# A change to a kernel

A Trainium2 kernel in raw Bass. Each change is traced through the code before it is run; then its result is given, and at the end why.

## The inputs

The reference program's inputs, by name, type and shape:

~~~text
x: float32 [3125, 128]
src: int32 [53125]
dst: int32 [53125]
edge_attr_128: float32 [53125, 128]
edge_type_32: int32 [53125]
edge_weight1: float32 [53125, 1]
L0_gnn_weight: float32 [8, 128, 128]
L0_gnn_w_comp: float32 [32, 8]
L0_gnn_bias_param: float32 [128]
L1_gnn_eps: float32 [1]
L1_gnn_W1: float32 [128, 256]
L1_gnn_b1: float32 [256]
L1_gnn_gamma: float32 [256]
L1_gnn_beta: float32 [256]
L1_gnn_W2: float32 [256, 128]
L1_gnn_b2: float32 [128]
~~~

## The kernel

This version passes the check below. Parts that the changes do not touch are left out, as marked.

~~~python
from contextlib import ExitStack
import concourse.bass as bass
from concourse import mybir
F32 = mybir.dt.float32
F16 = mybir.dt.float16
BF16 = mybir.dt.bfloat16
I32 = mybir.dt.int32
ALU = mybir.AluOpType
ACT = mybir.ActivationFunctionType
AX_X = mybir.AxisListType.X
AX_XY = mybir.AxisListType.XY
ENGINE = mybir.EngineType
P = 128
WIN = 20
FRONT = 12
SHIFT = 5
BACK = WIN - SHIFT
GROUP = 8
UNIT = 2
RING = 4
PAIR = 2
# ... lines 22 to 27 stand in the diff
BN_EPS = 1e-5
def gnn_resnorm_kernel(nc, x, src, dst, edge_attr, etype, norm, weight, w_comp, bias0,
                       eps, w1, b1, gamma, beta, w2, b2, out):
    N, F = x.shape
    E = src.shape[0]
    B = weight.shape[0]
    R = w_comp.shape[0]
    H = w1.shape[1]
    assert F == P and H == 2 * P and R == 32
    T = -(-E // P)
    U = T // UNIT
    GU = GROUP // UNIT
    COUPLES = U // 2
# ... lines 41 to 43 left out
    GROUPS = T // GROUP
    NP = N + WIN - 1
    WIDE = 125
    WIDES = -(-N // WIDE)
    assert WIDES * WIDE <= NP and 4 * WIDE <= 512
    CHUNKS = N // CHUNK
    REST = N - CHUNKS * CHUNK
    CT = CHUNK // P
    assert CHUNKS % 2 == 0 and 0 < REST <= P
# ... lines 53 to 57 left out
    HIGHS = -(-N // P)
    KEYS = HIGHS * WIN
    FAR = 4096.0
    PAIRS = GROUPS // PAIR
# ... lines 62 to 65 left out
    PU = PAIR * GU
# ... lines 67 to 70 left out
    LOOPED = CHUNKS - 1
# ... lines 72 to 74 left out
    FIRST = [-(-(done_unit(k) + 4) // 2) * 2 for k in range(LOOPED)]
# ... lines 76 to 91 left out
    def plan_runs():
        runs, reached, used = [], [0] * (BLOCKS - 1), {}
        for w in range(COUPLES):
            held = any(first - 2 <= 2 * w + 1 <= first + 15 for first in FIRST)
            ready = sum(2 * w >= first + 16 for first in FIRST)
# ... lines 97 to 110 left out
    RUNS, REACHED = plan_runs()
    NRUNS = len(RUNS)
    RUN_AT = {run[0]: n for n, run in enumerate(RUNS)}
    LAST_RUNS = [(b, REACHED[b] * CT) for b in range(BLOCKS - 1)]
    FILLS = [(b, first, LOOPED * CT) for b, first in LAST_RUNS if first < LOOPED * CT]
    LOAD_ORDER = [b for b, _, _ in FILLS] + [b for b in range(BLOCKS - 1) if REACHED[b] == LOOPED]
    FINALS = FILLS + [(b, LOOPED * CT, HIGHS) for b in range(BLOCKS - 1)] + [(BLOCKS - 1, 0, HIGHS)]
    FINAL_BANKS = (7, 3, 4, 6, 5, 1)
    LATE_CHUNKS = ((CHUNKS - 1, CHUNK), (CHUNKS, REST))
    ALL_CHUNKS = tuple((k, CHUNK) for k in range(CHUNKS)) + ((CHUNKS, REST),)
    OUT_BANKS = (4, 5, 6, 7, 2, 3, 0)
    def run_bank(n):
        return 6 + (RUNS[n][0] + 1) % 2
    def runs_before(w):
        return sum(run[0] < w for run in RUNS)
    def run_uses(n):
        return [m for m in range(n) if RUNS[m][4] == RUNS[n][4]]
    assert HIGHS * SPREAD % GROUP == 0
    adjacency = nc.dram_tensor("adjacency", (P, PAIRS, HIGHS * SPREAD), F16, kind="Internal").ap()
    x1_table = nc.dram_tensor("x1_table", (N, F), F32, kind="Internal").ap()
    with ExitStack() as ctx:
        def sb(name, shape, dt=F32):
            return ctx.enter_context(nc.sbuf_tensor(name, shape, dt))
        def sem(name):
            return ctx.enter_context(nc.semaphore(name))
        attrs = sb("attrs", [P, 2 * GROUP, F])
# ... lines 137 to 139 left out
        def weighted_tiles(s, i):
            lo = s * HALF * B * sum(WIDTHS) + i * HALF * B * WIDTHS[0]
            return weighted_flat[:, lo:lo + HALF * B * WIDTHS[i]].rearrange("p (t b n) -> p t b n", b=B, n=WIDTHS[i])
        rows_a = attrs[0:TQ, :, :].rearrange("p (i q) f -> p i q f", q=4)
        rows_b = weighted_flat[0:TQ, :].rearrange("p (i q f) -> p i q f", q=4, f=F)
# ... lines 145 to 161 left out
        adj_flat = sb("adj_flat", [P, 2 * HIGHS * SPREAD], F16)
        assert 2 * HIGHS * SPREAD >= 20 * P + 2 * T + 32 * TQ
        adj_ring = adj_flat[:, 0:2 * HIGHS * SPREAD].rearrange("p (s n) -> p s n", s=2)
        assert B * WIDE <= B * F
        dst_t = adj_flat[:, 20 * P:20 * P + 2 * T].bitcast(F32)
        quad_hot = adj_flat[:, 0:16 * P].bitcast(BF16).rearrange("p (s e) -> p s e", s=4)
        quad_rows = adj_flat[0:TQ, 20 * P + 2 * T:20 * P + 2 * T + 32 * TQ]
# ... lines 169 to 175 stand in the diff
        etype_hot_flat = sb("etype_hot", [P, 26 * P])
        assert 26 * P >= N and 52 * P >= KEYRING * UNIT * PITCH
        relation_col = sb("relation_col", [P, 1])
        comp_diag = sb("comp_diag", [P, 4, B])
        comp_left = sb("comp_left", [P, 4, B])
# ... lines 181 to 198 left out
        sums_flat = sb("sums_flat", [P, (B + 1) * NP + SPREAD])
        sums = sums_flat[:, 0:(B + 1) * NP].rearrange("p (b n) -> p b n", n=NP)
        key_hot = etype_hot_flat[:, 0:KEYRING * UNIT * PITCH // 2].bitcast(F16).rearrange("p (s t n) -> p s t n", t=UNIT, n=PITCH)
        x1_t = sums[:, B - 1, 0:N]
        gathered_flat = sb("gathered_flat", [P, RING * GROUP * (F + P // 2)])
        gathered = gathered_flat[:, 0:RING * GROUP * F].rearrange("p (t f) -> p t f", f=F)
# ... lines 205 to 211 left out
        OUT_AT = SIDE_AT + SIDES * HIGHS // 2 + 1
# ... lines 213 to 217 left out
        w2_sb = gathered_flat[:, OUT_AT + H:OUT_AT + 2 * H].rearrange("p (j o) -> p j o", j=2)
# ... lines 219 to 228 left out
        out_stage = gathered_flat[:, 0:HIGHS * F].rearrange("p (t f) -> p t f", f=F)
# ... lines 230 to 235 left out
        def x1_part(k, c):
            if k == CHUNKS:
                return sums[:, 2, CHUNK // 2 + c * F // 2:CHUNK // 2 + (c + 1) * F // 2].bitcast(BF16)
            return sums[:, 1 + c // 2, k * CHUNK + c % 2 * (CHUNK // 2):k * CHUNK + (c % 2 + 1) * (CHUNK // 2)].bitcast(BF16)
# ... lines 240 to 250 left out
        def run_buffer(n):
            place, tiles = RUNS[n][4], (RUNS[n][3] - RUNS[n][2]) * CT
            if place >= NEARS + FARS:
                return flat_rows(coef_flat, (place - NEARS - FARS) * RUN_TILES, tiles)
            return sums_rows(place % 2, place // 2 * RUN_WIDTH, tiles)
        def last_buffer(b):
            tiles, place = HIGHS - LAST_RUNS[b][1], LOAD_ORDER.index(b)
            if place < 4:
                return sums_rows(place % 2, 2 * RUN_WIDTH + place // 2 * LAST_WIDTH, tiles)
            if place < 6:
                return flat_rows(coef_flat, (place - 4) * 2 * LAST_WIDTH, tiles)
            if place < 8:
                return sums_rows(place % 2, 0, tiles)
            if place < 11:
                return flat_rows(gathered_flat, (place - 8) * 2 * LAST_WIDTH, tiles)
            return flat_rows(weighted_flat, 0, tiles)
        ROW_TILES = 23
        ROW_REST = BLOCK * (HIGHS - ROW_TILES) * SPREAD // 2
        assert BLOCK * ROW_TILES * SPREAD // 2 <= 26 * P and 2 * CHUNK + ROW_REST <= 2 * GROUP * F
        row_buffer = flat_rows(etype_hot_flat, 0, ROW_TILES)
        row_rest = flat_rows(attrs_flat, 2 * GROUP * F - ROW_REST, HIGHS - ROW_TILES)
        hidden = sums[:, 0:2, 0:N]
        bn_part = sb("bn_part", [P, 2, CHUNKS + 1, 6])
        bn_mv = sb("bn_mv", [P, 2, 2])
        bn_std = sb("bn_std", [P, 2])
        bn_rstd = sb("bn_rstd", [P, 2])
        bn_scale = sb("bn_scale", [P, 2])
        bn_ms = sb("bn_ms", [P, 2])
        bn_shift = sb("bn_shift", [P, 2])
        ln_part = sb("ln_part", [P, 2, CT, 6])
# ... lines 281 to 286 stand in the diff
        def wide_psum(b):
            return psum[:, b // 4, (b % 4) * WIDE:(b % 4 + 1) * WIDE]
        def adj_psum(u):
            return psum[:, 3 + u % 3, 0:KEYS]
        def adj_counts(u):
            return adj_psum(u).rearrange("p (h n) -> p h n", n=WIN)
        def pair_counts(p):
            return adj_ring[:, p % 2, :].rearrange("p (h n) -> p h n", n=SPREAD)
# ... lines 295 to 373 left out
        ln_stats = [sem(f"ln_stats{r}") for r in range(2)]
        ln_var = [sem(f"ln_var{r}") for r in range(2)]
        ln_std_ready = [sem(f"ln_std_ready{r}") for r in range(2)]
        ln_rstd_ready = [sem(f"ln_rstd_ready{r}") for r in range(2)]
# ... lines 378 to 383 left out
        hidden_ready = sem("hidden_ready")
        bn_step = sem("bn_step")
        bn_var = sem("bn_var")
        bn_std_ready = sem("bn_std_ready")
        bn_ready = sem("bn_ready")
# ... lines 389 to 394 stand in the diff
        block = ctx.enter_context(nc.Block())
        def wait_alone(engine, semaphore, value):
            engine.wait_ge(semaphore, value)
            engine.sem_inc(passed, 1)
        def read_flag(engine, which):
# ... lines 400 to 402 left out
        def chunk_pipeline(engine, *stages, order=None):
            def step(k, s):
                for lag in order or range(len(stages)):
                    stage = stages[lag]
                    if stage is None or isinstance(k, int) and not 0 <= k - lag <= CHUNKS:
                        continue
                    rest = isinstance(k, int) and k - lag == CHUNKS
                    stage(k - lag, (s - lag) % 2, REST if rest else CHUNK)
# ... lines 411 to 414 left out
            with engine.Fori(whole // 2, CHUNKS // 2) as i:
                for s in range(2):
                    step(i * 2 + s, s)
            for k in range(CHUNKS, CHUNKS + len(stages)):
                step(k, k % 2)
        def chunk_bank(k):
            return 2 if k == CHUNKS else 0 if k == CHUNKS - 1 else 6
        def tiles_of(n):
# ... lines 423 to 428 stand in the diff
        def _(sp):
            for s in range(2):
                sp.sem_inc(x1_out[s], 16)
            def load_rows(rows, ap, signal, spare=None):
                for lo, hi in ((0, MOST), (MOST, TQ - 1)):
# ... lines 434 to 452 left out
            def rows_of(table, k, n):
                if n == CHUNK:
                    return table[bass.ds(k * CHUNK, CHUNK), :].rearrange("(t p) f -> p t f", p=P)
                return table[k * CHUNK:k * CHUNK + n, :]
            with sp.If(wide < 1):
# ... lines 458 to 466 left out
                def store_adjacency(p):
                    sp.wait_ge(counts_added, (p + 1) * (PU - 1))
                    sp.dma_start(adjacency[:, p:p + 1, :].rearrange("p g n -> p (g n)"),
                                 adj_ring[:, p % 2, :]).then_inc(adj_out[p % 2], 16)
                def load_rows_of_x(k):
# ... lines 472 to 476 left out
                    if k < CHUNKS:
                        sp.dma_start(target.rearrange("p (t f) -> p t f", f=F), rows_of(x, k, CHUNK)).then_inc(rows_back, 16)
                    else:
                        sp.dma_start(target[0:REST, :], rows_of(x, k, REST)).then_inc(rest_back, 16)
# ... lines 481 to 485 left out
                def load_run(n):
                    w, b, first, last, place, step = RUNS[n]
# ... lines 488 to 496 left out
                    sp.dma_start(run_buffer(n), counts_of(b, first * CT, last * CT)).then_inc(run_in[place], 16)
                def last_use(places):
                    return 1 + max(n for n in range(NRUNS) if RUNS[n][4] in places)
                def load_last(b):
                    place = LOAD_ORDER.index(b)
                    stored(b)
                    if place < 4:
                        sp.wait_ge(x1_back, LOOPED)
                        sp.wait_ge(parts_ready, LOOPED)
# ... lines 506 to 533 left out
                sp.wait_ge(counts_mm, U)
# ... lines 535 to 537 left out
            with sp.Else():
# ... lines 539 to 541 left out
                with sp.Fori(0, T - 1) as t:
                    load_attr(t, edge_attr[bass.ds(t * P, P), :])
# ... lines 544 to 550 left out
                def store_x1(i, k, s, n):
                    wait_alone(sp, x1_ready, (k + 2) * CT + len(tiles_of(n)))
# ... lines 553 to 555 left out
                with sp.Fori(0, CHUNKS // 2 - 1) as i:
                    for s in range(2):
                        load_x(i * 2 + s + 2, s, CHUNK)
                        store_x1(i, i * 2 + s, s, CHUNK)
                load_x(CHUNKS, 0, REST)
                for s in range(2):
                    store_x1(CHUNKS // 2 - 1, CHUNKS - 2 + s, s, CHUNK)
                store_x1(CHUNKS // 2, CHUNKS, 0, REST)
# ... lines 564 to 570 stand in the diff
                store_out(k, n)
            sp.wait_ge(out_done, 16 * (CHUNKS + 1))
        @block.gpsimd
        def _(pool):
            nc.gpsimd.memset(ident[:, :], 0.0).then_inc(const_ready, 1)
# ... lines 576 to 592 left out
            def gather_unit(u):
                if u >= RU:
                    pool.wait_ge(sums_mm, (u - RU) // 2 + 1)
                for t in range(u * UNIT, (u + 1) * UNIT):
                    pool.indirect_dma_start(
                        gathered[:, t % (RING * GROUP), :], None, x[:, :],
                        bass.IndirectOffsetOnAxis(src_i[:, t:t + 1], 0)).then_inc(gather_in[u % RU], 16)
# ... lines 600 to 606 left out
            with pool.Else():
                for s in range(RU):
                    pool.wait_ge(gather_in[s], 16 * UNIT)
                for r, table in enumerate((x, x1_table)):
                    if r == 1:
                        pool.wait_ge(x1_out[0], 16 * (CHUNKS // 2 + 2))
                        pool.wait_ge(x1_out[1], 16 * (CHUNKS // 2 + 1))
                    with pool.Fori(0, T) as t:
                        wait_alone(pool, wide_slot[r], t + 1)
                        pool.indirect_dma_start(
                            gathered[:, 0, :], None, table[:, :],
                            bass.IndirectOffsetOnAxis(src_slots[:, 0:1], 0)).then_inc(wide_gather[r], 16)
        @block.scalar
        def _(act):
# ... lines 621 to 639 left out
            act.dma_start(w2_sb, w2.rearrange("(j p) o -> p j o", p=P)).then_inc(weights_in, 16)
            act.wait_ge(low_ready, 1)
            act.wait_ge(turned, 1)
            nc.scalar.activation(key_t[:, :], psum[:, 3, 0:T], ACT.Copy).then_inc(cols_copied, 1)
            nc.scalar.activation(dst_t[:, :], psum[:, 2, 0:T], ACT.Copy).then_inc(cols_copied, 1)
# ... lines 645 to 647 left out
            def zero_adjacency(s, j):
                size = HIGHS * SPREAD // GROUP
# ... lines 650 to 653 left out
            def copy_counts(u):
# ... lines 655 to 660 left out
                counts, target = adj_counts(u), pair_counts(p)
                if j == 0:
                    act.wait_ge(adj_zeroed, p + 1)
                else:
                    act.wait_ge(counts_copied, u)
                    if u > SIDES:
                        act.wait_ge(counts_added, (u - SIDES) - (u - SIDES) // PU)
                act.wait_ge(counts_mm, u + 1)
                if j == 0:
                    nc.scalar.activation(target[:, :, 0:WIN], counts, ACT.Copy).then_inc(counts_copied, 1)
# ... lines 671 to 675 left out
            def keep_agg(k, n):
                act.wait_ge(bases_mm, k + 1)
                nc.scalar.activation(chunk_row(0, k)[:, 0:n], psum[:, chunk_bank(k), 0:n], ACT.Relu,
                                     bias=bias0_col[:, 0:1]).then_inc(agg_kept, 1)
            def chunk_deviations(k, n):
                c, rows = len(tiles_of(n)), min(n, P)
                act.wait_ge(st_var, k * CT + c)
                nc.scalar.activation(ln_std[0:rows, k % 2, 0:c], ln_mv[0:rows, k % 2, 0:c, 1], ACT.Sqrt,
                                     bias=ln_eps_col[0:rows, 0:1]).then_inc(st_std, 1)
# ... lines 685 to 715 left out
            def wide_slots(r):
                for s in range(RU):
                    act.wait_ge(gather_in[s], 16 * UNIT)
                with act.Fori(0, T) as t:
                    act.wait_ge(wide_tile[r], t + 1)
                    nc.scalar.activation(src_slots[:, 0:1], src_i[:, bass.ds(t, 1)], ACT.Copy).then_inc(wide_slot[r], 1)
            def relu_agg(k, s, n):
                act.wait_ge(agg_mm, k + 1)
                act.wait_ge(agg_turned, k + 1)
                nc.scalar.activation(layer_stage[:, s, 0:n], psum[:, s, 0:n], ACT.Relu,
                                     bias=bias0_col[:, 0:1]).then_inc(agg_relu, 1)
            def deviations(r):
                def stage(k, s, n):
                    c, rows = len(tiles_of(n)), min(n, P)
                    act.wait_ge(ln_var[r], k * CT + c)
                    nc.scalar.activation(ln_std[0:rows, s, 0:c], ln_mv[0:rows, s, 0:c, 1], ACT.Sqrt,
                                         bias=ln_eps_col[0:rows, 0:1]).then_inc(ln_std_ready[r], 1)
                return stage
            def keep_x1(k, s, n):
                act.wait_ge(x1_turned, k + 3)
                nc.scalar.activation(x1_t[:, span(k, n)], psum[:, 4 + s, 0:n], ACT.Copy).then_inc(x1_t_ready, 1)
            with act.If(wide > 0):
# ... lines 738 to 740 left out
                chunk_pipeline(act, relu_agg, deviations(0), keep_x1)
                wide_slots(1)
            act.wait_ge(weights_in, 16 * 12)
            def keep_hidden(k, s, n):
                act.wait_ge(hidden_mm, k + 1)
                for j in range(2):
                    nc.scalar.activation(hidden[:, j, span(k, n)], psum[:, 2 * s + j, 0:n], ACT.Identity,
                                         bias=b1_col[:, j:j + 1]).then_inc(hidden_ready, 1)
            chunk_pipeline(act, keep_hidden)
            act.wait_ge(bn_var, 2)
            nc.scalar.activation(bn_std[:, :], bn_mv[:, :, 1], ACT.Sqrt, bias=ln_eps_col[:, 0:1]).then_inc(bn_std_ready, 1)
            act.wait_ge(bn_ready, 1)
            def relu_hidden(k, n):
                for j in range(2):
# ... lines 755 to 766 stand in the diff
            pe.sem_inc(agg_turned, 2)
            def turn(rows, bank):
                turned_rows = psum[:, bank, 0:T].rearrange("p (t q) -> p q t", q=4)
                for q in range(4):
# ... lines 771 to 775 left out
            def spread_quad(k):
                if k >= 2:
                    pe.wait_ge(quad_built, k - 1)
                nc.tensor.matmul(psum[:, 5 + k % 2, 0:4 * P],
# ... lines 780 to 782 left out
            for place, col in ((0, base_col), (U, high_col)):
                unit_rows = psum[0:1, 4, place:place + U].rearrange("p (t h) -> p h t", h=2)
# ... lines 785 to 799 left out
            def coefficient_products(k):
# ... lines 801 to 807 left out
                tiles = psum[:, 7 - c % 2 * 7, k % 2 * 16 * B:(k % 2 + 1) * 16 * B].rearrange("p (j q b) -> p q j b", q=4, b=B)
# ... lines 809 to 821 left out
            def narrow_sums():
# ... lines 823 to 859 left out
                def bases(k, n, first, last):
                    bank = psum[:, chunk_bank(k), 0:n]
                    for b in range(first, last):
                        product = nc.tensor.matmul(bank, w_base[:, b, :], sums[:, b, k * CHUNK:k * CHUNK + n],
                                                   start=(b == 0), stop=(b == B - 1))
                    if last == B:
                        product.then_inc(bases_mm, 1)
                def turn_back(k, n):
                    pe.wait_ge(agg_kept, k + 1)
                    for i, rows in tiles_of(n):
                        last = nc.tensor.transpose(psum[0:rows, chunk_bank(k), i * P:(i + 1) * P],
                                                   chunk_row(0, k)[:, i * P:i * P + rows], ident[:, :])
                    last.then_inc(agg_back, 1)
                def turn_norm(k, n):
                    pe.wait_ge(st_norm, k * CT + len(tiles_of(n)))
                    for i, rows in tiles_of(n):
                        last = nc.tensor.transpose(psum[:, chunk_bank(k), i * P:i * P + rows],
                                                   chunk_row(2, k)[0:rows, i * P:(i + 1) * P], ident[0:rows, 0:rows])
                    last.then_inc(x1_back, 1)
# ... lines 879 to 889 stand in the diff
                    counts = buffer.rearrange("p g (h n) -> p g h n", n=SPREAD)
                    return [(h, counts[:, :, h - at, :]) for h in range(first, last)]
                def run_products(n):
                    w, b, first, last, place, step = RUNS[n]
                    pe.wait_ge(run_in[place], 16 * (len(run_uses(n)) + 1))
                    pe.wait_ge(parts_ready, last)
                    before = [m for m in range(n) if run_bank(m) == run_bank(n)]
                    if before:
                        pe.wait_ge(nbr_added, BLOCK * (before[-1] + 1))
                    if run_bank(n) == 6:
                        pe.wait_ge(x1_kept, sum(start <= 2 * w for start in FIRST))
                    block_products(run_bank(n), tiles_in(run_buffer(n), first * CT, first * CT, last * CT))
                pe.wait_ge(weights_in, 16 * 12)
                for u in range(U):
# ... lines 904 to 906 left out
                    for k in range(LOOPED):
                        step = u - FIRST[k]
                        if step == 0:
                            pe.wait_ge(added, done_unit(k))
                            own_bank = [m for m in range(runs_before(u // 2)) if run_bank(m) == 6]
                            if own_bank:
                                pe.wait_ge(nbr_added, BLOCK * (own_bank[-1] + 1))
# ... lines 914 to 922 left out
                def final_products(n):
                    b, first, last = FINALS[n]
                    bank = FINAL_BANKS[n % len(FINAL_BANKS)]
                    if b < BLOCKS - 1:
                        pe.wait_ge(last_in[LOAD_ORDER.index(b)], 16)
                        tiles = tiles_in(last_buffer(b), LAST_RUNS[b][1], first, last)
                    else:
                        pe.wait_ge(row_in, 16 * 2)
                        tiles = tiles_in(row_buffer, 0, 0, ROW_TILES) + tiles_in(row_rest, ROW_TILES, ROW_TILES, HIGHS)
                    pe.wait_ge(parts_ready, CHUNKS + 1 if last == HIGHS else LOOPED)
                    if n >= len(FINAL_BANKS):
                        pe.wait_ge(nbr_added, BLOCK * (NRUNS + n + 1 - len(FINAL_BANKS)))
                    elif bank < 6:
                        pe.wait_ge(counts_copied, U)
                    else:
                        pe.wait_ge(nbr_added, BLOCK * (1 + max(m for m in range(NRUNS) if run_bank(m) == bank)))
                        pe.wait_ge(x1_kept, LOOPED)
                    block_products(bank, tiles)
                pe.wait_ge(added, U)
# ... lines 942 to 984 left out
            def turn_x1(k, s, n):
                pe.wait_ge(x1_ready, (k + 2) * CT + len(tiles_of(n)))
                pe.wait_ge(x1_t_ready, k + 1)
                for i, rows in tiles_of(n):
                    last = nc.tensor.transpose(psum[:, 4 + s, i * P:i * P + rows], node_stage[0:rows, s, i, :],
# ... lines 990 to 1000 left out
            def into_hidden(k, s, n):
                pe.wait_ge(hidden_ready, k * 2 + 2)
                for j in range(2):
                    last = nc.tensor.matmul(psum[:, 2 * s + j, 0:n], w1_sb[:, j * P:(j + 1) * P],
                                            sums[:, B, span(k, n)], start=True, stop=True)
# ... lines 1006 to 1008 left out
            def x1_into_out(k, n):
                if OUT_BANKS[k] < 4:
                    pe.wait_ge(hidden_ready, 18 if OUT_BANKS[k] < 2 else 16)
                for i, rows in tiles_of(n):
# ... lines 1013 to 1031 stand in the diff
            steps = [0]
            def link(instruction):
                steps[0] += 1
                instruction.then_inc(prep, 1)
                dve.wait_ge(prep, steps[0])
# ... lines 1037 to 1040 left out
            dve.sem_inc(x1_ready, 2 * CT)
# ... lines 1042 to 1047 left out
            nc.vector.tensor_copy(src_i[:, :], psum[:, 0, 0:T]).then_inc(src_i_ready, 1)
# ... lines 1049 to 1051 left out
            nc.vector.scalar_tensor_tensor(low_t[:, :], key_t[:, :].bitcast(I32), -float(P), src_i[:, :], ALU.mult,
                                           ALU.add).then_inc(low_ready, 1)
# ... lines 1054 to 1065 left out
            for i in range(UNIT):
                last = nc.vector.scalar_tensor_tensor(key_rows[:, i::UNIT, :], high_rows[:, i::UNIT, :],
# ... lines 1068 to 1076 left out
            nc.vector.tensor_tensor(comp_parts[:, 2, :], comp_rest, comp_parts[:, 1, :], ALU.subtract).then_inc(comp_split, 1)
# ... lines 1078 to 1090 left out
            def coefficients(c):
                dve.wait_ge(coef_mm, 2 * c + 2)
                nc.vector.tensor_tensor(
# ... lines 1094 to 1096 left out
                    ALU.mult).then_inc(coef_ready, 1)
            def places_hot(g, s):
                for i, n in enumerate(WIDTHS):
                    last = nc.vector.tensor_tensor(
# ... lines 1101 to 1104 left out
            def weight_hot(g, s):
                dve.wait_ge(hot_ready, g + 1)
                for i, n in enumerate(WIDTHS):
                    last = nc.vector.tensor_tensor(
                        weighted_tiles(s % 2, i), hot_tiles(s % 2, i).unsqueeze(2).to_broadcast([P, HALF, B, n]),
                        coef[:, g * GROUP + i:(g + 1) * GROUP:UNIT, :].unsqueeze(3).to_broadcast([P, HALF, B, n]),
                        ALU.mult)
# ... lines 1112 to 1116 left out
            nc.vector.tensor_copy(norm_t[:, :], psum[:, 0, 0:T]).then_inc(norm_ready, 1)
            dve.wait_ge(norm_ready, 1)
            dve.wait_ge(cols_turned, 1)
            link(nc.vector.tensor_copy(unit_row, psum[0:1, 4, 0:U]))
            unit_bases = unit_row.rearrange("p (g j) -> p g j", j=GU)
# ... lines 1122 to 1124 left out
            nc.vector.tensor_tensor(in_pairs(behind), in_pairs(unit_bases),
                                    in_pairs(unit_bases)[:, :, 0:1, 0:1].to_broadcast([1, PAIRS, PAIR, GU]),
                                    ALU.subtract)
            nc.vector.tensor_copy(ahead, unit_bases)
            nc.vector.scalar_tensor_tensor(excess[0], unit_row[:, 1:U], float(1 - WIN), unit_row[:, 0:U - 1],
                                           ALU.add, ALU.subtract)
            nc.vector.tensor_tensor(excess[1], psum[0:1, 4, U:2 * U - 1], unit_row[:, 1:U], ALU.subtract)
# ... lines 1132 to 1137 stand in the diff
            link(nc.vector.tensor_copy(excess[5], psum[0:1, 4, 2 * U:2 * U + 8]))
            link(nc.vector.tensor_reduce(extremes[:, 0:1], excess_row, AX_X, ALU.max))
            nc.vector.tensor_scalar(wide_flag[:, :], extremes[:, 0:1], 0.0, None, ALU.is_gt).then_inc(flag_ready, 1)
            dve.wait_ge(low_ready, 1)
            nc.vector.tensor_copy(rel_t[:, :], psum[:, 1, 0:T]).then_inc(rel_copied, 1)
            def mask_last(*tables):
                dve.wait_ge(rel_copied, 1)
                dve.wait_ge(cols_copied, 2)
                nc.vector.tensor_scalar(own_col[:, :], iota_col[:, :], float(P - FRESH), None, ALU.is_ge).then_inc(masked, 1)
                dve.wait_ge(masked, 1)
                last_cols = [cols[:, T - 1:T] for cols in tables]
                for last_col in last_cols:
                    last = nc.vector.tensor_scalar(last_col, last_col, FAR, own_col[:, 0:1], ALU.add, ALU.mult)
                last.then_inc(masked, 1)
                dve.wait_ge(masked, 2)
                for last_col in last_cols:
                    last = nc.vector.tensor_scalar(last_col, last_col, -FAR, None, ALU.add)
# ... lines 1155 to 1180 left out
            def chunk_residual(k, n):
                c, rows = len(tiles_of(n)), min(n, P)
                node = chunk_row(2, k)[0:rows, 0:c * P]
                if k < CHUNKS:
# ... lines 1185 to 1188 left out
                nc.vector.tensor_tensor(node, psum[0:rows, chunk_bank(k), 0:c * P], chunk_row(1, k)[0:rows, 0:c * P],
                                        ALU.add).then_inc(res_done, 1)
                dve.wait_ge(res_done, k + 1)
                for i, top in tiles_of(n):
                    nc.vector.bn_stats(ln_part[0:top, k % 2, i, :], node[0:top, i * P:(i + 1) * P]).then_inc(st_stats, 1)
                dve.wait_ge(st_stats, k * CT + c)
                for i, top in tiles_of(n):
                    nc.vector.bn_aggr(ln_mv[0:top, k % 2, i, :], ln_part[0:top, k % 2, i, :]).then_inc(st_var, 1)
            def chunk_norm(k, n):
                c, top = len(tiles_of(n)), min(n, P)
                node = chunk_row(2, k)
                dve.wait_ge(st_std, k + 1)
                nc.vector.reciprocal(ln_rstd[0:top, k % 2, 0:c], ln_std[0:top, k % 2, 0:c]).then_inc(st_rstd, 1)
                dve.wait_ge(st_rstd, k + 1)
                for i, rows in tiles_of(n):
                    tile = node[0:rows, i * P:(i + 1) * P]
                    nc.vector.tensor_scalar(tile, tile, ln_mv[0:rows, k % 2, i, 0:1], ln_rstd[0:rows, k % 2, i:i + 1],
                                            ALU.subtract, ALU.mult).then_inc(st_norm, 1)
            def chunk_split(k, n, half):
                c, rows = len(tiles_of(n)), min(n, P)
# ... lines 1209 to 1214 stand in the diff
                    nc.vector.tensor_tensor(rest, x1, part[0], ALU.subtract).then_inc(parts_step, 1)
                else:
                    dve.wait_ge(parts_step, k * 3 + 2)
# ... lines 1218 to 1223 stand in the diff
                nc.vector.scalar_tensor_tensor(total, x1_t[:, k * CHUNK:k * CHUNK + n], one_eps[:, 0:1], total,
                                               ALU.mult, ALU.add).then_inc(own_added, 1)
            def block_bases(b):
                return nc.values_load_multi_w_load_instructions(
                    base_row[0:1, :, 0, :].rearrange("p (g h) j -> p g h j", h=PAIR)[:, b * BLOCK:(b + 1) * BLOCK, 0, 0],
                    engines=(ENGINE.DVE,), min_val=0,
                    max_val=N - 1, skip_runtime_bounds_check_because="bases are node numbers")[1]
# ... lines 1231 to 1240 stand in the diff
                for u in range(KEYRING - 1):
                    keys_hot(u)
                def shared_column(u, share):
                    p = u // PU
                    dve.wait_ge(counts_copied, u + 1)
                    dve.wait_ge(side_ready, u - u // PU)
                    if u % PU > 1:
                        dve.wait_ge(counts_added, u - 1 - u // PU)
                    shared = pair_counts(p)[:, :, bass.ds(share, 1)]
                    nc.vector.tensor_tensor(shared, side[:, u % SIDES, :].unsqueeze(2), shared, ALU.add).then_inc(counts_added, 1)
                waiting = []
                for w in range(COUPLES):
                    g = 2 * w // GU
                    if w % 2 == 0:
# ... lines 1255 to 1257 left out
                        shares = [nc.s_assert_within(place, 0, SPREAD - WIN, skip_runtime_bounds_check_because=
                                                     "the flag says so") for place in places[GU:2 * GU]]
                    if w - 1 in RUN_AT:
                        firsts = block_bases(RUNS[RUN_AT[w - 1]][1])
                    dve.wait_ge(sums_mm, w + 1)
                    if runs_before(w - 1) > runs_before(w - 2):
                        dve.wait_ge(nbr_added, BLOCK * runs_before(w - 1))
                    for k in range(LOOPED):
                        if w == FIRST[k] // 2 + 9:
                            dve.wait_ge(own_added, k + 1)
                    for j in range(2):
                        u = 2 * w + j
                        window = sums[:, :, bass.ds(places[u % GU], WIN)]
                        if u:
                            dve.wait_ge(added, u)
                        nc.vector.tensor_tensor(window, unit_psum(u), window, ALU.add).then_inc(added, 1)
                    for u in (2 * w + KEYRING - 1, 2 * w + KEYRING):
                        if u < U:
                            keys_hot(u)
                    if w - 1 in RUN_AT:
                        n = RUN_AT[w - 1]
                        dve.wait_ge(added, 2 * w + 2)
                        add_block(n, run_bank(n), firsts)
                    for u, share in waiting:
                        if u % PU:
                            shared_column(u, share)
                    waiting = [(2 * w + j, shares[(2 * w + j) % GU]) for j in range(2)]
                    for k in range(LOOPED):
                        if w == FIRST[k] // 2 + 3:
                            chunk_residual(k, CHUNK)
                        if w == FIRST[k] // 2 + 5:
                            chunk_norm(k, CHUNK)
                            chunk_split(k, CHUNK, 0)
                        if w == FIRST[k] // 2 + 6:
                            chunk_split(k, CHUNK, 1)
                        if w == FIRST[k] // 2 + 8:
                            dve.wait_ge(added, 2 * w + 2)
                            dve.wait_ge(nbr_added, BLOCK * runs_before(w))
# ... lines 1296 to 1301 stand in the diff
                for u, share in waiting:
                    if u % PU:
                        shared_column(u, share)
                dve.wait_ge(added, U)
                if COUPLES - 1 in RUN_AT:
                    add_block(NRUNS - 1, run_bank(NRUNS - 1), block_bases(RUNS[-1][1]))
                for k, n in LATE_CHUNKS:
                    chunk_residual(k, n)
                for k, n in LATE_CHUNKS:
# ... lines 1311 to 1313 left out
                for n, (b, first, last) in enumerate(FINALS):
                    if n == len(FILLS):
                        dve.wait_ge(nbr_added, BLOCK * (NRUNS + n))
                        for k, size in LATE_CHUNKS:
                            chunk_own(k, size)
                        dve.wait_ge(own_added, CHUNKS + 1)
# ... lines 1320 to 1322 left out
                dve.wait_ge(nbr_added, BLOCK * (NRUNS + len(FINALS)))
            def bias_x1():
                nc.vector.tensor_scalar(x1_t[:, :], x1_t[:, :], b2_col[:, 0:1], None, ALU.add).then_inc(x1_biased, 1)
            def wide_round(r):
                adds = 2 if r == 0 else 1
                with dve.Fori(0, T) as t:
                    with dve.Fori(0, WIDES) as w:
                        j = t * WIDES + w
                        dve.wait_ge(wide_add[r], j * adds + 1)
                        nc.vector.tensor_scalar(wide_hot_sb[:, :], iota_wide[:, :], wide_starts[:, bass.ds(w, 1)],
                                                dst_t[:, bass.ds(t, 1)], ALU.add, ALU.is_equal).then_inc(wide_hot[r], 1)
                        if r == 0:
                            dve.wait_ge(wide_hot[r], j + 1)
                            nc.vector.tensor_tensor(
                                wide_weighted[:, :, :], wide_hot_sb[:, :].unsqueeze(1).to_broadcast([P, B, WIDE]),
                                coef[:, bass.ds(t, 1), :].rearrange("p t b -> p (t b)").unsqueeze(2)
                                .to_broadcast([P, B, WIDE]), ALU.mult).then_inc(wide_select, 1)
                        dve.wait_ge(wide_mm[r], j + 1)
                        if r == 0:
                            window = sums[:, 0:B, bass.ds(w * WIDE, WIDE)].rearrange("p (h b) n -> p h b n", b=4)
                            nc.vector.tensor_tensor(
                                window, psum[:, 0:B // 4, 0:4 * WIDE].rearrange("p h (b n) -> p h b n", b=4),
                                window, ALU.add).then_inc(wide_add[r], 1)
                        window = sums[:, B, bass.ds(w * WIDE, WIDE)]
                        nc.vector.tensor_tensor(window, wide_psum(B), window, ALU.add).then_inc(wide_add[r], 1)
# ... lines 1348 to 1350 left out
            def statistics(r, k, s, n, source):
                for i, rows in tiles_of(n):
                    nc.vector.bn_stats(ln_part[0:rows, s, i, :], source(i, rows)).then_inc(ln_stats[r], 1)
                wait_alone(dve, ln_stats[r], k * CT + len(tiles_of(n)))
                for i, rows in tiles_of(n):
                    nc.vector.bn_aggr(ln_mv[0:rows, s, i, :], ln_part[0:rows, s, i, :]).then_inc(ln_var[r], 1)
            def normalise(r, k, s, n, source, target, signal):
                c, top = len(tiles_of(n)), min(n, P)
                dve.wait_ge(ln_std_ready[r], k + 1)
                nc.vector.reciprocal(ln_rstd[0:top, s, 0:c], ln_std[0:top, s, 0:c]).then_inc(ln_rstd_ready[r], 1)
                dve.wait_ge(ln_rstd_ready[r], k + 1)
                for i, rows in tiles_of(n):
                    nc.vector.tensor_scalar(target(i, rows), source(i, rows), ln_mv[0:rows, s, i, 0:1],
                                            ln_rstd[0:rows, s, i:i + 1], ALU.subtract, ALU.mult).then_inc(signal, 1)
            def first_residual(k, s, n):
# ... lines 1366 to 1370 left out
                nc.vector.tensor_tensor(node_stage[0:rows, s, 0:c, :],
                                        psum[0:rows, 2 + s, 0:c * P].rearrange("p (t f) -> p t f", f=F),
                                        x_stage[0:rows, s, 0:c, :], ALU.add).then_inc(res_ready[0], 1)
# ... lines 1374 to 1378 left out
            def add_own(k, s, n):
                dve.wait_ge(x1_t_ready, k + 3)
                total = sums[:, B, span(k, n)]
                nc.vector.scalar_tensor_tensor(total, x1_t[:, span(k, n)], one_eps[:, 0:1], total,
                                               ALU.mult, ALU.add).then_inc(own_added, 1)
            dve.wait_ge(weights_in, 16 * 12)
            link(nc.vector.tensor_scalar(one_eps[:, :], eps_col[:, :], 1.0, None, ALU.add))
# ... lines 1386 to 1388 left out
            with dve.Else():
# ... lines 1390 to 1393 left out
                dve.wait_ge(own_added, CHUNKS + 1)
                bias_x1()
                wide_round(1)
            def hidden_stats(k, s, n):
                dve.wait_ge(hidden_ready, k * 2 + 6)
                for j in range(2):
                    nc.vector.bn_stats(bn_part[:, j, bass.ds(k, 1), :].rearrange("p a c -> p (a c)"),
                                       hidden[:, j, span(k, n)]).then_inc(bn_step, 1)
            chunk_pipeline(dve, hidden_stats)
            dve.wait_ge(bn_step, 2 * (CHUNKS + 1))
            for j in range(2):
                nc.vector.bn_aggr(bn_mv[:, j, :], bn_part[:, j, :, :].rearrange("p k c -> p (k c)")).then_inc(bn_var, 1)
            dve.wait_ge(bn_std_ready, 1)
            link(nc.vector.reciprocal(bn_rstd[:, :], bn_std[:, :]))
            link(nc.vector.tensor_tensor(bn_scale[:, :], bn_rstd[:, :], gamma_col[:, :], ALU.mult))
            link(nc.vector.tensor_tensor(bn_ms[:, :], bn_mv[:, :, 0], bn_scale[:, :], ALU.mult))
            nc.vector.tensor_tensor(bn_shift[:, :], beta_col[:, :], bn_ms[:, :], ALU.subtract).then_inc(bn_ready, 1)
# ... lines 1411 to 1421 stand in the diff
                    second_norm(k - 1, CHUNK)
            second_norm(CHUNKS, REST)
_INS = ['x', 'src', 'dst', 'edge_attr_128', 'edge_type_32', 'edge_weight1', 'L0_gnn_weight', 'L0_gnn_w_comp',
        'L0_gnn_bias_param', 'L1_gnn_eps', 'L1_gnn_W1', 'L1_gnn_b1', 'L1_gnn_gamma', 'L1_gnn_beta', 'L1_gnn_W2',
        'L1_gnn_b2']
# ... lines 1427 to 1443 left out
~~~

## The check

Each version is built for the chip and then run in the instruction-level simulator with its race detector on. The run must end, and the outputs must be finite and agree with the reference within bounds. A version can fail by a data race, a semaphore race, a deadlock, NaN or inf, wrong values, a read of memory that it has not written, or a refusal by the build. The simulator fills memory that was never written with NaN and refuses most reads of bytes that still belong to an earlier tile.

## Change 1, to the kernel above

~~~diff
--- before.py
+++ after.py
@@ -22,6 +22,7 @@
 KEYRING = 6
 SLOTS = 4
 SPREAD = 144
+SPAN = 132
 BLOCK = 2
 CHUNK = 512
 LN_EPS = 1e-5
@@ -169,7 +170,7 @@
         etype16_rows = adj_flat[0:TQ, 16 * P:20 * P].rearrange("p (q e) -> p q e", q=4)
         etype_rows = coef_flat[0:TQ, 0:4 * P].bitcast(I32).rearrange("p (q e) -> p q e", q=4)
         unit_row = coef_flat[0:1, 8 * P:8 * P + U]
-        ranges = (U - 1, U - 1, U, U, LOOPED, 8)
+        ranges = (U - 1, U - 1, U, U, LOOPED, 8, PAIRS)
         excess = [coef_flat[0:1, 10 * P + sum(ranges[:i]):10 * P + sum(ranges[:i + 1])] for i in range(len(ranges))]
         excess_row = coef_flat[0:1, 10 * P:10 * P + sum(ranges)]
         assert U <= 2 * P and 10 * P + sum(ranges) <= T * B
@@ -281,6 +282,7 @@
         ln_mv = sb("ln_mv", [P, 2, CT, 2])
         ln_std = sb("ln_std", [P, 2, CT])
         ln_rstd = sb("ln_rstd", [P, 2, CT])
+        ln_shift = sb("ln_shift", [P, 2, CT])
         psum = ctx.enter_context(nc.psum_tensor("psum", [P, 8, 512], F32))
         def unit_psum(u):
             return psum[:, u // 2 % 3, u % 2 * (B + 1) * WIN:(u % 2 + 1) * (B + 1) * WIN].rearrange("p (b n) -> p b n", n=WIN)
@@ -389,6 +391,9 @@
         relu_ready = sem("relu_ready")
         out_mm = sem("out_mm")
         x1_biased = sem("x1_biased")
+        rest_zeroed = sem("rest_zeroed")
+        shift_ready = sem("shift_ready")
+        out_shared = sem("out_shared")
         out_ready = sem("out_ready")
         out_done = sem("out_done")
         passed = sem("passed")
@@ -423,6 +428,8 @@
             return [(i, min(P, n - i * P)) for i in range(-(-n // P))]
         def span(k, n):
             return bass.ds(k * CHUNK, n)
+        def out_count(k):
+            return CT // 2 * (k + 1) if k < CHUNKS else CT // 2 * CHUNKS + 1
         attr_tiles = edge_attr[0:(T - 1) * P, :].rearrange("(t p) f -> p t f", p=P)
         last_edges = slice(E - P, E)
         @block.sync
@@ -564,7 +571,8 @@
                 sp.wait_ge(x1_out[0], 16 * (CHUNKS // 2 + 2))
                 sp.wait_ge(x1_out[1], 16 * (CHUNKS // 2 + 1))
             def store_out(k, n):
-                sp.wait_ge(out_ready, k * CT + len(tiles_of(n)))
+                sp.wait_ge(out_ready, out_count(k))
+                sp.wait_ge(out_shared, CT // 2 * min(k + 1, CHUNKS))
                 sp.dma_start(rows_of(out, k, n), out_stage[:, k * CT:(k + 1) * CT, :] if n == CHUNK
                              else out_stage[0:n, k * CT, :]).then_inc(out_done, 16)
             for k, n in ALL_CHUNKS:
@@ -755,12 +763,20 @@
                     units = hidden[:, j, k * CHUNK:k * CHUNK + n]
                     nc.scalar.activation(units, units, ACT.Relu, bias=bn_shift[:, j:j + 1],
                                          scale=bn_scale[:, j:j + 1]).then_inc(relu_ready, 1)
+            def normalise_shared(k):
+                act.wait_ge(shift_ready, k + 1)
+                for i in range(CT // 2):
+                    nc.scalar.activation(out_stage[:, k * CT + i, :], psum[:, OUT_BANKS[k], i * P:(i + 1) * P], ACT.Identity,
+                                         bias=ln_shift[:, k % 2, i:i + 1],
+                                         scale=ln_rstd[:, k % 2, i:i + 1]).then_inc(out_shared, 1)
+            for k, n in ALL_CHUNKS[0:3]:
+                relu_hidden(k, n)
             for k, n in ALL_CHUNKS:
-                relu_hidden(k, n)
-                if k >= 2:
-                    deviations(1)(k - 2, k % 2, CHUNK)
-            for k, n in LATE_CHUNKS:
                 deviations(1)(k, k % 2, n)
+                if k >= 1:
+                    normalise_shared(k - 1)
+                if k + 3 <= CHUNKS:
+                    relu_hidden(*ALL_CHUNKS[k + 3])
         @block.tensor
         def _(pe):
             pe.sem_inc(x1_turned, 2)
@@ -879,11 +895,10 @@
                 def block_products(bank, tiles):
                     for h, counts in tiles:
                         k, i = h // CT, h % CT
-                        rows = REST if k == CHUNKS else P
                         for c in range(3):
-                            product = nc.tensor.matmul(psum[:, bank, 0:BLOCK * SPREAD],
-                                                       x1_part(k, c)[0:rows, i * F:(i + 1) * F],
-                                                       counts[0:rows, :, :], start=(h == tiles[0][0] and c == 0),
+                            product = nc.tensor.matmul(psum[:, bank, 0:BLOCK * SPAN],
+                                                       x1_part(k, c)[:, i * F:(i + 1) * F],
+                                                       counts[:, :, 0:SPAN], start=(h == tiles[0][0] and c == 0),
                                                        stop=(h == tiles[-1][0] and c == 2))
                     product.then_inc(nbr_mm, 1)
                 def tiles_in(buffer, at, first, last):
@@ -1013,19 +1028,23 @@
                     first = k * CHUNK + i * P
                     nc.tensor.matmul(psum[0:rows, OUT_BANKS[k], i * P:(i + 1) * P], x1_t[:, first:first + rows],
                                      ident[:, :], start=(i == 0), stop=False)
-            pe.wait_ge(x1_biased, 1)
-            for k, n in ALL_CHUNKS:
-                x1_into_out(k, n)
             def into_out(k, n):
                 for j in range(2):
                     pe.wait_ge(relu_ready, 2 * k + j + 1)
                     for i, rows in tiles_of(n):
                         first = k * CHUNK + i * P
-                        last = nc.tensor.matmul(psum[0:rows, OUT_BANKS[k], i * P:(i + 1) * P],
-                                                hidden[:, j, first:first + rows], w2_sb[:, j, :],
-                                                start=False, stop=(j == 1 and (i + 1) * P >= n))
-                last.then_inc(out_mm, 1)
+                        product = nc.tensor.matmul(psum[0:rows, OUT_BANKS[k], i * P:(i + 1) * P],
+                                                   hidden[:, j, first:first + rows], w2_sb[:, j, :],
+                                                   start=False, stop=(j == 1 and (i + 1) * P >= n))
+                        if j == 1:
+                            product.then_inc(out_mm, 1)
+            pe.wait_ge(x1_biased, 1)
+            for k, n in ALL_CHUNKS[0:CHUNKS - 1]:
+                x1_into_out(k, n)
             for k, n in ALL_CHUNKS:
+                if k == 1:
+                    for late in LATE_CHUNKS:
+                        x1_into_out(*late)
                 into_out(k, n)
         @block.vector
         def _(dve):
@@ -1132,6 +1151,8 @@
             link(nc.vector.scalar_tensor_tensor(
                 excess[4], iota_win[0:1, 1:LOOPED + 1], float(CHUNK),
                 unit_row[:, done_unit(0):done_unit(LOOPED - 1) + 1:STRIDE], ALU.mult, ALU.subtract))
+            nc.vector.scalar_tensor_tensor(excess[6], psum[0:1, 4, U + PU - 1:2 * U:PU], float(1 - SPAN),
+                                           unit_row[:, 0:U:PU], ALU.add, ALU.subtract)
             nc.vector.tensor_scalar(in_groups(excess[2]), behind, float(WIN - SPREAD), None, ALU.add)
             nc.vector.tensor_scalar(in_groups(excess[3]), behind, -1.0, None, ALU.mult)
             dve.wait_ge(turned, 1)
@@ -1209,6 +1230,8 @@
                 x1, rest = chunk_row(2, k)[0:rows, 0:c * P], chunk_row(3, k)[0:rows, 0:c * P]
                 part = [x1_part(k, i)[0:rows, 0:c * P] for i in range(3)]
                 if half == 0:
+                    if k == CHUNKS:
+                        dve.wait_ge(rest_zeroed, 1)
                     dve.wait_ge(st_norm, k * CT + c)
                     nc.vector.tensor_scalar(part[0], x1, 1.0, None, ALU.mult).then_inc(parts_step, 1)
                     dve.wait_ge(parts_step, k * 3 + 1)
@@ -1218,6 +1241,8 @@
                     nc.vector.tensor_scalar(part[1], rest, 1.0, None, ALU.mult).then_inc(parts_step, 1)
                     dve.wait_ge(parts_step, k * 3 + 3)
                     nc.vector.tensor_tensor(part[2], rest, part[1], ALU.subtract).then_inc(parts_ready, 1)
+            def zero_rest_parts():
+                nc.vector.memset(sums[:, 2, CHUNK // 2:CHUNK // 2 + 3 * F // 2], 0.0).then_inc(rest_zeroed, 1)
             def chunk_own(k, n):
                 dve.wait_ge(x1_kept, k + 1)
                 total = sums[:, B, k * CHUNK:k * CHUNK + n]
@@ -1231,10 +1256,10 @@
             def add_block(n, bank, firsts):
                 dve.wait_ge(nbr_mm, n + 1)
                 for j in range(BLOCK):
-                    window = sums_flat[:, bass.ds(firsts[j] + B * NP, SPREAD)]
+                    window = sums_flat[:, bass.ds(firsts[j] + B * NP, SPAN)]
                     if BLOCK * n + j:
                         dve.wait_ge(nbr_added, BLOCK * n + j)
-                    nc.vector.tensor_tensor(window, psum[:, bank, j * SPREAD:(j + 1) * SPREAD], window,
+                    nc.vector.tensor_tensor(window, psum[:, bank, j * SPAN:(j + 1) * SPAN], window,
                                             ALU.add).then_inc(nbr_added, 1)
             def narrow_sums():
                 dve.wait_ge(cols_copied, 2)
@@ -1296,6 +1321,8 @@
                             chunk_own(k, CHUNK)
                     if w == 4:
                         mask_last(rel_t, key_t)
+                    if w == FIRST[0] // 2 + 12:
+                        zero_rest_parts()
                     if w % 2 == 1 and g + 2 < GROUPS:
                         places_hot(g + 2, g)
                         weight_hot(g + 2, g)
@@ -1411,11 +1438,27 @@
             def out_tile(k, i, rows):
                 return psum[0:rows, OUT_BANKS[k], i * P:(i + 1) * P]
             def second_stats(k, n):
-                dve.wait_ge(out_mm, k + 1)
-                statistics(1, k, k % 2, n, lambda i, rows: out_tile(k, i, rows))
+                for i, rows in tiles_of(n):
+                    dve.wait_ge(out_mm, k * CT + i + 1)
+                    nc.vector.bn_stats(ln_part[0:rows, k % 2, i, :], out_tile(k, i, rows)).then_inc(ln_stats[1], 1)
+                dve.wait_ge(ln_stats[1], k * CT + len(tiles_of(n)))
+                for i, rows in tiles_of(n):
+                    nc.vector.bn_aggr(ln_mv[0:rows, k % 2, i, :], ln_part[0:rows, k % 2, i, :]).then_inc(ln_var[1], 1)
             def second_norm(k, n):
-                normalise(1, k, k % 2, n, lambda i, rows: out_tile(k, i, rows),
-                          lambda i, rows: out_stage[0:rows, k * CT + i, :], out_ready)
+                c, top = len(tiles_of(n)), min(n, P)
+                dve.wait_ge(ln_std_ready[1], k + 1)
+                if k >= 2:
+                    dve.wait_ge(out_shared, CT // 2 * (k - 1))
+                nc.vector.reciprocal(ln_rstd[0:top, k % 2, 0:c], ln_std[0:top, k % 2, 0:c]).then_inc(ln_rstd_ready[1], 1)
+                dve.wait_ge(ln_rstd_ready[1], k + 1)
+                if k < CHUNKS:
+                    nc.vector.scalar_tensor_tensor(ln_shift[:, k % 2, :], ln_mv[:, k % 2, :, 0], -1.0, ln_rstd[:, k % 2, :],
+                                                   ALU.mult, ALU.mult).then_inc(shift_ready, 1)
+                for i, rows in tiles_of(n):
+                    if i >= CT // 2 or k == CHUNKS:
+                        nc.vector.tensor_scalar(out_stage[0:rows, k * CT + i, :], out_tile(k, i, rows),
+                                                ln_mv[0:rows, k % 2, i, 0:1], ln_rstd[0:rows, k % 2, i:i + 1],
+                                                ALU.subtract, ALU.mult).then_inc(out_ready, 1)
             for k, n in ALL_CHUNKS:
                 second_stats(k, n)
                 if k:
~~~

### Trace

1. Hunks in order.
 - `SPAN = 132`; `ranges` gains the entry PAIRS, making `excess[6]` in `coef_flat`.
 - `ln_shift` [P, 2, CT]; semaphores `rest_zeroed`, `shift_ready`, `out_shared`; helper `out_count`; new waits in `store_out`.
 - ACT tail reordered; `normalise_shared` reads banks `OUT_BANKS[k]`.
 - `block_products` uses SPAN columns and all 128 rows.
 - PE tail: `out_mm` rises per tile; the last two `x1_into_out` calls move after `into_out(0)`.
 - DVE: `excess[6]`, `zero_rest_parts`, `rest_zeroed` wait, `add_block` with SPAN, new `second_stats` and `second_norm`.

2. `excess[6]`. GU = 8/2 = 4 and PU = 2*4 = 8, so both slices `U + PU - 1:2 * U:PU` and `0:U:PU` give U/8 = PAIRS elements. One input is PSUM and the other SBUF, which is legal. `unit_row` was linked. The high row was behind `cols_turned`, since `excess[1]` already reads it there. The reduce over `excess_row` follows the linked copy of `excess[5]`, a later instruction in the strict FIFO of this engine, so the completion waited for comes after `excess[6]`. The value is high + 1 - 132 - base; above 0 it selects the wide path, so a narrow pair fits in 132 columns.

3. SPAN in the products. Output `0:BLOCK * SPAN` is 264 fp32 = 1056 bytes, one bank; the rhs is [128, 2, 132]. `add_block` reads `j * SPAN:(j + 1) * SPAN`, i.e. 0:132 and 132:264. The window end shrinks from +144 to +132, so no bound is crossed. The dropped columns 132..143 hold no edge by step 2.

4. Full rows for tile CHUNKS. Does a read above REST meet stale data? `x1_part(CHUNKS, c)` covers columns 256 + 64c to 320 + 64c of `sums[:, 2]`, so c = 0..2 gives 256..448; the memset covers 256 to 256 + 192 = 448. It is the same range. `chunk_split(CHUNKS, ., 0)` waits `rest_zeroed` >= 1 before writing rows 0:REST, and PE waits `parts_ready` CHUNKS + 1, which is downstream. The zero rows multiply counts loaded for the tile; the load helper is left out.

5. Does the memset hit live data of chunk 0? Parts of chunk 0 lie in `sums[:, 1, 0:512]` and `sums[:, 2, 0:256]`, so 256..448 is outside them. `chunk_own(0)` at `FIRST[0] // 2 + 8` waits `x1_kept`, before the memset at +12, while the split at +5 and +6 has read x1. The layouts of `chunk_row` and `sums_rows` are left out; the printed lines show no overlap.

6. Semaphore counts in the tail, with seven `OUT_BANKS`, so CHUNKS = 6 and CT = 4. `out_mm`: 4 per full chunk and 1 for the rest; the wait `k * CT + i + 1` fits. `out_ready`: 2 per chunk, then 1; `out_count(6)` = 13. `out_shared`: 2 for each of k = 0..5; `store_out` asks at most 12. `shift_ready` reaches 6, and `normalise_shared(5)` asks 6.

7. Can the tail deadlock? ACT runs relu 0, 1, 2; dev 0, relu 3; dev 1, shared 0, relu 4; dev 2, shared 1, relu 5; and so on to dev 6, shared 5. DVE runs stats 0, stats 1, norm 0, stats 2, norm 1, stats 3, norm 2. dev 2 needs stats 2, for which relu 2 was issued early. norm 2 needs `out_shared` 2, from shared 0, which needs norm 0. The last, norm 6, needs 10, from shared 4 at ACT step 5. Every wait is served.

8. Slot reuse. `ln_rstd` and `ln_shift` slot k%2 are overwritten in norm k after `out_shared` >= 2(k - 1), which is the end of shared k - 2. `ln_std` slot k%2 is rewritten by dev k after the `bn_aggr` of k, queued behind norm k - 2. `ln_mv` of k + 2 is written after norm k + 1, hence after dev k + 1. The affine is rstd*x - mean*rstd, the correct normalisation.

9. Moved `x1_into_out`. Chunks 5 and 6 use banks 3 and 0, with waits 16 and 18 retained, and `start=(i == 0)` comes before their own `into_out`. Different banks keep the accumulation bits of chunk 0 intact.

10. Bank traffic in `into_out`. Formerly one increment of `out_mm` ended a chunk, so DVE read only a finished bank. Now `product.then_inc(out_mm, 1)` fires per tile. For k = 0, PE finishes columns 0:128 of bank 4 and goes on to write 128:256 of bank 4; DVE passes `out_mm` >= 1 and starts `bn_stats` on columns 0:128 of bank 4. No line holds PE back. The bytes differ, but bank and quadrants are equal. The Trainium skill's PSUM page says TensorE write and VectorE read of one bank and quadrant at once is a collision, even at disjoint columns.

11. Bank traffic in the normalisation. `shift_ready` rises before DVE's two `tensor_scalar` instructions on columns 256:512 of `OUT_BANKS[k]`. ACT, released by that same increment, reads columns 0:256 of the same bank with `psum[:, OUT_BANKS[k], i * P:(i + 1) * P]`. Does another wait part them? ACT waits only `shift_ready`; DVE waits `out_shared` only for k - 2. For k = 0: bank 4, both engines free, no order. The same PSUM page counts reads against reads as collisions too. In byte terms the halves are disjoint, so a purely byte-wise detector would not object.

12. Weighing. Arithmetic, counts, rewritten slots and zeroed rows close. What remains is steps 10 and 11: two unordered pairs on one PSUM bank, repeated for each full chunk and likely on any schedule. Step 10 is met first, at chunk 0 of the output stage. The check names a PSUM bank conflict as a data race, so the forecast is that kind of failure; the doubt is whether disjoint columns of one bank are reported.

Verdict before the run: it fails with a data race (chance of passing: 42 in 100).

### Result

The version failed with a data race.

~~~text
PsumBankConflict: PSUM bank conflict (core 0): DVE READ(psum) and the earlier PE WRITE(psum) both use PSUM bank 4, partitions 0-31, and nothing orders them: the earlier instruction is PE instruction #2940 and engine DVE is only synchronized with PE instructions through #2939.
Prior Instruction I-9674 :  PE Matmult out=[dt.float32@psum_set+2176:[[4096, 128], [1, 128]]] in=[dt.float32@gathered_flat_set+5996:[[6144, 128], [1, 128]], dt.float32@sums_flat_set+3272:[[28440, 128], [1, 128]]] start_tensor_calc=False stop_tensor_calc=False tile_size=(128, 128) tile_position=(0, 0)  update:S[out_mm]++1
Current Instruction I-17143 : DVE BNStats wait:S[out_mm]>=1 out=[dt.float32@ln_part_set:[[48, 128], [1, 6]]] in=[dt.float32@psum_set+2048:[[4096, 128], [1, 128]]]  update:S[ln_stats1]++1
~~~

## Trying a fix

Step 10: BNStats reads `psum` offset 2048 after `out_mm` >= 1, while PE #2940 writes offset 2176, both bank 4; DVE knows PE only through #2939. Statistics must await the chunk's last product. Step 11's ACT/DVE pair needs ordering too: ACT must also await `out_ready`.

~~~diff
--- before.py
+++ after.py
@@ -766,4 +766,5 @@
             def normalise_shared(k):
                 act.wait_ge(shift_ready, k + 1)
+                act.wait_ge(out_ready, out_count(k))
                 for i in range(CT // 2):
                     nc.scalar.activation(out_stage[:, k * CT + i, :], psum[:, OUT_BANKS[k], i * P:(i + 1) * P], ACT.Identity,
@@ -1439,6 +1440,6 @@
                 return psum[0:rows, OUT_BANKS[k], i * P:(i + 1) * P]
             def second_stats(k, n):
+                dve.wait_ge(out_mm, k * CT + len(tiles_of(n)))
                 for i, rows in tiles_of(n):
-                    dve.wait_ge(out_mm, k * CT + i + 1)
                     nc.vector.bn_stats(ln_part[0:rows, k % 2, i, :], out_tile(k, i, rows)).then_inc(ln_stats[1], 1)
                 dve.wait_ge(ln_stats[1], k * CT + len(tiles_of(n)))
~~~

DVE now starts after PE's last write to the bank, at counts 4 to 24 and 25. ACT starts on it after DVE's two tiles, at `out_ready` 2 to 12. No cycle arises: norm k - 1 precedes shared k - 1 and needs only shared k - 3. Each output bank serves one chunk. The risk is a wrong value or race behind this one, in the shared normalisation or in left-out lines. Chance of passing: 88 in 100.

The patched version passed the check.

The run confirms the patched version in the simulator (it was not run on a chip); no run tested either wait alone. The patch cures the fault: both pairs on an output bank are now ordered. It gives up the statistics' start before the chunk's last product and the overlap of ACT and DVE within a bank. The split of the normalisation stays; the increments of `out_mm` per tile remain, but no wait needs them singly.

## Why change 1 failed

The rule comes from the message and the PSUM page of the Trainium skill: order two engines by bank and quadrant, not by address.

Before the change, `last.then_inc(out_mm, 1)` stood after all tiles of a chunk and met `dve.wait_ge(out_mm, k + 1)`, and DVE alone read the output banks.

A chip would be harmed where the two accesses overlap in time: the page measured a collision error for TensorE writes against VectorE reads, disjoint columns included, and colliding readers mostly get wrong data.

The trace in hindsight. The forecast before the first run was right. Step 10 decided it.

Step 8 is false in "`ln_mv` of k + 2 is written after norm k + 1": the loop issues `second_stats(k)` and then the norm of k - 1, so stats k + 2 follow norm k and precede norm k + 1. The slot is still safe against ACT: deviation k + 1 reads the other slot, and norm k waits for deviation k, the last ACT read of this one.

Step 12 is false in "The check names a PSUM bank conflict as a data race": the check lists a data race without naming PSUM banks, and only the result shows that such a conflict counts as one. The doubt in step 12, whether disjoint columns of one bank are reported, is settled for a PE write against a DVE read. Step 11's ACT and DVE pair was never run without the other fault, so no run shows whether the check reports it; the patched version orders it. Step 4 leaned on the left-out load helper, and step 5 on left-out layouts.

To carry over. When a completion signal on a PSUM result is moved from the end of a bank to each tile, or one bank's readers are split between engines, check that no other engine still accesses that bank and quadrant, even in other columns.
